# Rescheduling of the expert gate/up matmuls around the router stage of the last layer

A Trainium2 kernel in raw Bass, reviewed for correctness before it was run.

## The reference

~~~python
import numpy as np
import jax
import jax.numpy as jnp
def _softmax(x, axis=-1):
    return jax.nn.softmax(x, axis=axis)
def _gelu(x):
    return jax.nn.gelu(x, approximate=True)
def _silu(x):
    return jax.nn.silu(x)
def _sigmoid(x):
    return jax.nn.sigmoid(x)
def _layernorm(x, axis=-1, eps=1e-05):
    m = jnp.mean(x, axis=axis, keepdims=True)
    v = jnp.var(x, axis=axis, keepdims=True)
    return (x - m) / jnp.sqrt(v + eps)
def _scatter_add(tgt, idx, src, axis=0):
    return tgt.at[idx].add(src)
def _segment_sum(src, seg, n):
    return jax.ops.segment_sum(src, seg, n)
kernel_name = 'mk_seq_preln_d2_jaxref_r8_5cf0f2'
def setup_inputs(seed: int=0):
    np.random.seed(seed)
    _w = jnp.asarray
    def _L0_attn_setup():
        import jax, jax.numpy as jnp
        import numpy as np
        NUM_HEADS = 16
        WINDOW = 32
        LN_EPS = 1e-05
        key = jax.random.key(seed)
        k1, k2, k3 = jax.random.split(key, 3)
        B, L, D = (2, 256, 128)
        x = jax.random.normal(k1, (B, L, D), dtype=jnp.float32)
        w_qkv = jax.random.normal(k2, (3 * D, D), dtype=jnp.float32) * 0.02
        w_out = jax.random.normal(k3, (D, D), dtype=jnp.float32) * 0.02
        gamma = jnp.ones((D,), dtype=jnp.float32)
        beta = jnp.zeros((D,), dtype=jnp.float32)
        return {'x': x, 'w_qkv': w_qkv, 'w_out': w_out, 'gamma': gamma, 'beta': beta}
    _L0_attn_in = _L0_attn_setup()
    def _L0_ffn_setup():
        import jax, jax.numpy as jnp
        import numpy as np
        DIM = 128
        def _reference_tuple_inner(x, W_r, W_k, W_v, mu_r, mu_k):
            B, T, C = x.shape
            x_prev = jnp.concatenate([jnp.zeros((B, 1, C), x.dtype), x[:, :-1, :]], axis=1)
            xr = mu_r * x + (1.0 - mu_r) * x_prev
            xk = mu_k * x + (1.0 - mu_k) * x_prev
            r = jax.nn.sigmoid(jnp.einsum('btc,dc->btd', xr, W_r))
            k = jnp.einsum('btc,dc->btd', xk, W_k)
            k_act = jnp.square(jax.nn.relu(k))
            out = r * jnp.einsum('btc,dc->btd', k_act, W_v)
            new_state = x[:, -1, :]
            return (out, new_state)
        key = jax.random.key(seed)
        ks = jax.random.split(key, 6)
        B, T, C = (8, 256, DIM)
        x = jax.random.normal(ks[0], (B, T, C), dtype=jnp.float32)
        s = 1.0 / np.sqrt(C)
        W_r = jax.random.uniform(ks[1], (C, C), jnp.float32, -s, s)
        W_k = jax.random.uniform(ks[2], (C, C), jnp.float32, -s, s)
        W_v = jax.random.uniform(ks[3], (C, C), jnp.float32, -s, s)
        mu_r = jax.random.uniform(ks[4], (C,), jnp.float32)
        mu_k = jax.random.uniform(ks[5], (C,), jnp.float32)
        return {'x': x, 'W_r': W_r, 'W_k': W_k, 'W_v': W_v, 'mu_r': mu_r, 'mu_k': mu_k}
    _L0_ffn_in = _L0_ffn_setup()
    def _L1_attn_setup():
        import jax, jax.numpy as jnp
        import numpy as np
        DIM = 128
        NUM_HEADS = 16
        HEAD_DIM = DIM // NUM_HEADS
        SCALE = HEAD_DIM ** (-0.5)
        def alibi_slopes(num_heads):
            x = (2 ** 8) ** (1.0 / num_heads)
            return jnp.array([1.0 / x ** (i + 1) for i in range(num_heads)], dtype=jnp.float32)
        key = jax.random.key(seed)
        ks = jax.random.split(key, 6)
        B, N = (2, 256)
        x = jax.random.normal(ks[0], (B, N, DIM), dtype=jnp.float32)
        s = DIM ** (-0.5)
        Wq = jax.random.normal(ks[1], (DIM, DIM), dtype=jnp.float32) * s
        Wk = jax.random.normal(ks[2], (DIM, DIM), dtype=jnp.float32) * s
        Wv = jax.random.normal(ks[3], (DIM, DIM), dtype=jnp.float32) * s
        Wp = jax.random.normal(ks[4], (DIM, DIM), dtype=jnp.float32) * s
        bp = jnp.zeros((DIM,), dtype=jnp.float32)
        return {'x': x, 'Wq': Wq, 'Wk': Wk, 'Wv': Wv, 'Wp': Wp, 'bp': bp}
    _L1_attn_in = _L1_attn_setup()
    def _L1_ffn_setup():
        import jax, jax.numpy as jnp
        import numpy as np
        E = 16
        G = 4
        EPG = E // G
        K = 4
        TOPK_GROUP = 2
        PER_GROUP_K = K // TOPK_GROUP
        def _route(xf, router_w, correction_bias):
            S = xf.shape[0]
            logits = xf @ router_w.T
            scores = jax.nn.sigmoid(logits)
            sb = scores + correction_bias
            grp_top = jax.lax.top_k(sb.reshape(S, G, EPG), PER_GROUP_K)[0]
            group_scores = grp_top.sum(axis=-1)
            _, group_idx = jax.lax.top_k(group_scores, TOPK_GROUP)
            group_mask = jnp.zeros((S, G), sb.dtype).at[jnp.arange(S)[:, None], group_idx].set(1.0)
            score_mask = jnp.broadcast_to(group_mask[:, :, None], (S, G, EPG)).reshape(S, E)
            masked = jnp.where(score_mask > 0, sb, -jnp.inf)
            _, topk_idx = jax.lax.top_k(masked, K)
            w = jnp.take_along_axis(scores, topk_idx, axis=1)
            w = w / (w.sum(axis=-1, keepdims=True) + 1e-20)
            return (topk_idx, w, scores)
        key = jax.random.key(seed)
        ks = jax.random.split(key, 9)
        B, T, C, H, HS = (2, 128, 128, 32, 256)
        std = 0.02
        return {'x': jax.random.normal(ks[0], (B, T, C), jnp.float32), 'router_w': jax.random.normal(ks[1], (E, C), jnp.float32) * std, 'correction_bias': jnp.zeros((E,), jnp.float32), 'gate_w': jax.random.normal(ks[2], (E, C, H), jnp.float32) * std, 'up_w': jax.random.normal(ks[3], (E, C, H), jnp.float32) * std, 'down_w': jax.random.normal(ks[4], (E, H, C), jnp.float32) * std, 'shared_gate_w': jax.random.normal(ks[5], (HS, C), jnp.float32) * std, 'shared_up_w': jax.random.normal(ks[6], (HS, C), jnp.float32) * std, 'shared_down_w': jax.random.normal(ks[7], (C, HS), jnp.float32) * std}
    _L1_ffn_in = _L1_ffn_setup()
    _d = {'L0_attn_x': _L0_attn_in['x'], 'L0_attn_w_qkv': _L0_attn_in['w_qkv'], 'L0_attn_w_out': _L0_attn_in['w_out'], 'L0_attn_gamma': _L0_attn_in['gamma'], 'L0_attn_beta': _L0_attn_in['beta'], 'L0_ffn_W_r': _L0_ffn_in['W_r'], 'L0_ffn_W_k': _L0_ffn_in['W_k'], 'L0_ffn_W_v': _L0_ffn_in['W_v'], 'L0_ffn_mu_r': _L0_ffn_in['mu_r'], 'L0_ffn_mu_k': _L0_ffn_in['mu_k'], 'L1_attn_Wq': _L1_attn_in['Wq'], 'L1_attn_Wk': _L1_attn_in['Wk'], 'L1_attn_Wv': _L1_attn_in['Wv'], 'L1_attn_Wp': _L1_attn_in['Wp'], 'L1_attn_bp': _L1_attn_in['bp'], 'L1_ffn_router_w': _L1_ffn_in['router_w'], 'L1_ffn_correction_bias': _L1_ffn_in['correction_bias'], 'L1_ffn_gate_w': _L1_ffn_in['gate_w'], 'L1_ffn_up_w': _L1_ffn_in['up_w'], 'L1_ffn_down_w': _L1_ffn_in['down_w'], 'L1_ffn_shared_gate_w': _L1_ffn_in['shared_gate_w'], 'L1_ffn_shared_up_w': _L1_ffn_in['shared_up_w'], 'L1_ffn_shared_down_w': _L1_ffn_in['shared_down_w']}
    _x0 = _d['L0_attn_x']
    _d['L0_attn_x'] = jax.random.normal(jax.random.fold_in(jax.random.key(seed), 1), (1, 2048, 128), dtype=_x0.dtype)
    del _x0
    return _d
def reference(L0_attn_x, L0_attn_w_qkv, L0_attn_w_out, L0_attn_gamma, L0_attn_beta, L0_ffn_W_r, L0_ffn_W_k, L0_ffn_W_v, L0_ffn_mu_r, L0_ffn_mu_k, L1_attn_Wq, L1_attn_Wk, L1_attn_Wv, L1_attn_Wp, L1_attn_bp, L1_ffn_router_w, L1_ffn_correction_bias, L1_ffn_gate_w, L1_ffn_up_w, L1_ffn_down_w, L1_ffn_shared_gate_w, L1_ffn_shared_up_w, L1_ffn_shared_down_w):
    def _L0_attn_ref(x, w_qkv, w_out, gamma, beta):
        import jax, jax.numpy as jnp
        import numpy as np
        NUM_HEADS = 16
        WINDOW = 32
        LN_EPS = 1e-05
        B, L, D = x.shape
        H = NUM_HEADS
        HD = D // H
        residual = x
        mu = jnp.mean(x, axis=-1, keepdims=True)
        var = jnp.mean(jnp.square(x - mu), axis=-1, keepdims=True)
        xn = (x - mu) * jax.lax.rsqrt(var + LN_EPS) * gamma + beta
        qkv = jnp.einsum('bld,ed->ble', xn, w_qkv).reshape(B, L, 3, H, HD)
        qkv = jnp.transpose(qkv, (2, 0, 3, 1, 4))
        q, k, v = (qkv[0], qkv[1], qkv[2])
        scores = jnp.einsum('bhqd,bhkd->bhqk', q, k) / jnp.sqrt(jnp.float32(HD))
        idx = jnp.arange(L)
        band = jnp.abs(idx[:, None] - idx[None, :]) <= WINDOW // 2
        scores = jnp.where(band[None, None], scores, -jnp.inf)
        attn = jax.nn.softmax(scores, axis=-1)
        out = jnp.einsum('bhqk,bhkd->bhqd', attn, v)
        out = jnp.transpose(out, (0, 2, 1, 3)).reshape(B, L, D)
        return residual + jnp.einsum('bld,ed->ble', out, w_out)
    def _L0_ffn_ref(x, W_r, W_k, W_v, mu_r, mu_k):
        import jax, jax.numpy as jnp
        import numpy as np
        DIM = 128
        def _reference_tuple_inner(x, W_r, W_k, W_v, mu_r, mu_k):
            B, T, C = x.shape
            x_prev = jnp.concatenate([jnp.zeros((B, 1, C), x.dtype), x[:, :-1, :]], axis=1)
            xr = mu_r * x + (1.0 - mu_r) * x_prev
            xk = mu_k * x + (1.0 - mu_k) * x_prev
            r = jax.nn.sigmoid(jnp.einsum('btc,dc->btd', xr, W_r))
            k = jnp.einsum('btc,dc->btd', xk, W_k)
            k_act = jnp.square(jax.nn.relu(k))
            out = r * jnp.einsum('btc,dc->btd', k_act, W_v)
            new_state = x[:, -1, :]
            return (out, new_state)
        return _reference_tuple_inner(x, W_r, W_k, W_v, mu_r, mu_k)[0]
    def _L1_attn_ref(x, Wq, Wk, Wv, Wp, bp):
        import jax, jax.numpy as jnp
        import numpy as np
        DIM = 128
        NUM_HEADS = 16
        HEAD_DIM = DIM // NUM_HEADS
        SCALE = HEAD_DIM ** (-0.5)
        def alibi_slopes(num_heads):
            x = (2 ** 8) ** (1.0 / num_heads)
            return jnp.array([1.0 / x ** (i + 1) for i in range(num_heads)], dtype=jnp.float32)
        B, N, C = x.shape
        H, D = (NUM_HEADS, HEAD_DIM)
        q = (x @ Wq.T).reshape(B, N, H, D).transpose(0, 2, 1, 3)
        k = (x @ Wk.T).reshape(B, N, H, D).transpose(0, 2, 1, 3)
        v = (x @ Wv.T).reshape(B, N, H, D).transpose(0, 2, 1, 3)
        rel = (jnp.arange(N)[None, :] - jnp.arange(N)[:, None]).astype(jnp.float32)
        bias = alibi_slopes(H)[:, None, None] * rel
        score = jnp.einsum('bhnd,bhmd->bhnm', q, k) / SCALE + bias[None]
        attn = jax.nn.softmax(score, axis=-1)
        out = jnp.einsum('bhnm,bhmd->bhnd', attn, v)
        out = out.transpose(0, 2, 1, 3).reshape(B, N, C)
        return out @ Wp.T + bp
    def _L1_ffn_ref(x, router_w, correction_bias, gate_w, up_w, down_w, shared_gate_w, shared_up_w, shared_down_w):
        import jax, jax.numpy as jnp
        import numpy as np
        E = 16
        G = 4
        EPG = E // G
        K = 4
        TOPK_GROUP = 2
        PER_GROUP_K = K // TOPK_GROUP
        def _route(xf, router_w, correction_bias):
            S = xf.shape[0]
            logits = xf @ router_w.T
            scores = jax.nn.sigmoid(logits)
            sb = scores + correction_bias
            grp_top = jax.lax.top_k(sb.reshape(S, G, EPG), PER_GROUP_K)[0]
            group_scores = grp_top.sum(axis=-1)
            _, group_idx = jax.lax.top_k(group_scores, TOPK_GROUP)
            group_mask = jnp.zeros((S, G), sb.dtype).at[jnp.arange(S)[:, None], group_idx].set(1.0)
            score_mask = jnp.broadcast_to(group_mask[:, :, None], (S, G, EPG)).reshape(S, E)
            masked = jnp.where(score_mask > 0, sb, -jnp.inf)
            _, topk_idx = jax.lax.top_k(masked, K)
            w = jnp.take_along_axis(scores, topk_idx, axis=1)
            w = w / (w.sum(axis=-1, keepdims=True) + 1e-20)
            return (topk_idx, w, scores)
        B, T, C = x.shape
        S = B * T
        xf = x.reshape(S, C)
        sg = xf @ shared_gate_w.T
        su = xf @ shared_up_w.T
        shared_out = jax.nn.silu(sg) * su @ shared_down_w.T
        topk_idx, w, _scores = _route(xf, router_w, correction_bias)
        combine = jnp.zeros((S, E), xf.dtype).at[jnp.arange(S)[:, None], topk_idx].add(w)
        g = jnp.einsum('sc,ech->esh', xf, gate_w)
        u = jnp.einsum('sc,ech->esh', xf, up_w)
        h = jax.nn.silu(g) * u
        hw = h * combine.T[:, :, None]
        routed = jnp.einsum('esh,ehc->sc', hw, down_w)
        return (shared_out + routed).reshape(B, T, C)
    x = L0_attn_x
    x = x + _L0_attn_ref(_layernorm(x, axis=-1), L0_attn_w_qkv, L0_attn_w_out, L0_attn_gamma, L0_attn_beta)
    x = x + _L0_ffn_ref(_layernorm(x, axis=-1), L0_ffn_W_r, L0_ffn_W_k, L0_ffn_W_v, L0_ffn_mu_r, L0_ffn_mu_k)
    x = x + _L1_attn_ref(_layernorm(x, axis=-1), L1_attn_Wq, L1_attn_Wk, L1_attn_Wv, L1_attn_Wp, L1_attn_bp)
    x = x + _L1_ffn_ref(_layernorm(x, axis=-1), L1_ffn_router_w, L1_ffn_correction_bias, L1_ffn_gate_w, L1_ffn_up_w, L1_ffn_down_w, L1_ffn_shared_gate_w, L1_ffn_shared_up_w, L1_ffn_shared_down_w)
    return x
_drawn_inputs = setup_inputs
def setup_inputs(seed=0):
    import zlib
    import numpy as np
    out = dict(_drawn_inputs(seed))
    spreads = {'L0_attn_gamma': (1.0, 0.6),
     'L0_attn_beta': (0.0, 0.8),
     'L1_attn_bp': (0.0, 0.1),
     'L1_ffn_correction_bias': (0.0, 0.8)}
    factors = {'L0_attn_w_qkv': 6.679,
     'L0_attn_w_out': 6.66,
     'L0_ffn_W_r': 3.68,
     'L0_ffn_mu_r': 7.345,
     'L1_ffn_router_w': 8.0,
     'L1_ffn_gate_w': 8.0,
     'L1_ffn_up_w': 8.0,
     'L1_ffn_down_w': 8.0,
     'L1_ffn_shared_gate_w': 8.0,
     'L1_ffn_shared_up_w': 8.0,
     'L1_ffn_shared_down_w': 8.0}
    for name, (base, spread) in spreads.items():
        noise = np.random.default_rng([zlib.crc32(name.encode()), seed]).standard_normal(out[name].shape)
        drawn = base * np.exp(spread * noise) if base else spread * noise
        out[name] = jnp.asarray(drawn.astype(out[name].dtype))
    for name, factor in factors.items():
        out[name] = (out[name] * factor).astype(out[name].dtype)
    return out
~~~

## The kernel before

This version passed the check below.

Parts that the change does not touch are left out, as marked.

~~~python
from contextlib import ExitStack
import concourse.bass as bass
import numpy as np
from concourse import mybir
F32 = mybir.dt.float32
BF16 = mybir.dt.bfloat16
U32 = mybir.dt.uint32
ALU = mybir.AluOpType
ACT = mybir.ActivationFunctionType
AX = mybir.AxisListType
P = 128
T, C = 2048, 128
NT = T // P
H, HD = 16, 8
PAD = 16
CHUNK = 512
NC = T // CHUNK
TPC = CHUNK // P
EPS = 1e-5
HIGH, MID, LOW = range(3)
PAIRS = [(HIGH, HIGH), (HIGH, MID), (HIGH, LOW), (MID, HIGH), (MID, MID), (LOW, HIGH)]
RUNS = [[(0, 3, HIGH, 0), (3, 2, MID, 0), (5, 1, LOW, 0)], [(0, 3, HIGH, 1), (3, 2, HIGH, 1), (5, 1, HIGH, 0)]]
ROW_BIAS = HD * len(PAIRS)
ROW_MAX = ROW_BIAS + 3
ROW_PAD = ROW_MAX + 3
KR = 96
WK = PAD + T + PAD
HALF = 16
QB = P - 2 * HALF
NB = -(-T // QB)
G = 4
HG = H // G
VC = HD + 1
SECOND_HALF = (PAD + T // 2 - P) // QB + 1
ADD_LAG, STAT_LAG, NORM_LAG, TURN_LAG, KEEP_LAG = 3, 6, 7, 10, 9
FIRST_UNIT = list(range(0, 32, 2)) + list(range(1, 32, 2))
MASKED = -1e30
A_BANKS = (0, 1, 7)
LAST_BANKS = (4, 5, 0, 1)
E, TOPK, EG, TOPG, HE, HS = 16, 4, 4, 2, 32, 256
MT_R = E * HE // P
MT_S = HS // P
MT = MT_R + MT_S
EARLY = 14
MT_ORDER = list(range(MT_R, MT)) + list(range(MT_R))
class Count:
    def __init__(self, eng, sem, base=0):
        self.eng, self.sem, self.n = eng, sem, base
    def up(self, ins):
        ins.then_inc(self.sem, 1)
        self.n = self.n + 1
    def settle(self):
        self.eng.wait_ge(self.sem, self.n)
def build(nc, a, out):
    ctx = ExitStack()
    with ctx:
        def sb(name, shape, dt=F32):
            return ctx.enter_context(nc.sbuf_tensor(name, shape, dt))
        def sem(name):
            return ctx.enter_context(nc.semaphore(name))
        QA = sb("QA", [P, H, T], BF16)
        KA = sb("KA", [P, H, WK], BF16)
        X = sb("X", [P, NT, C])
        big = sb("big", [P, G * T])
        OT = big[:, :].rearrange("p (g n) -> p g n", g=G)
        q_parts = big[:, 0:3 * T // 2].bitcast(BF16).rearrange("p (i n) -> p i n", i=3)
        k_parts = big[:, 3 * T // 2:3 * (T + WK) // 2].bitcast(BF16).rearrange("p (i n) -> p i n", i=3)
        V = sb("V", [P, NB, H, VC])
        V1 = V[:, 0:NT, :, :]
        ring = sb("ring", [P, 8 * CHUNK + 64])
        PR = ring[:, 0:8 * CHUNK].rearrange("p (b n) -> p b n", b=8)
        XT = ring[:, 0:WK]
        xhat = ring[:, WK:WK + 2 * CHUNK].rearrange("p (b t c) -> p b t c", b=2, t=TPC)
        resid = ring[:, WK + 2 * CHUNK:WK + 4 * CHUNK].rearrange("p (b n) -> p b n", b=2)
        masked = ring[0:QB, 4 * CHUNK:8 * CHUNK].rearrange("p (b h n) -> p b h n", b=G, h=HG)
        vflat = V[:, :, :, :].rearrange("p a b c -> p (a b c)")
        mix = vflat[:, 0:6 * CHUNK].rearrange("p (b n) -> p b n", b=6)
        On = vflat[:, 0:2 * C].rearrange("p (b c) -> p b c", b=2)
        OnT = vflat[:, 2 * C:4 * C].rearrange("p (b c) -> p b c", b=2)
        wqkv = [sb("wqkv0", [P, 3 * C]), sb("wqkv1", [P, 3 * C])]
        wo = [sb("wo0", [P, C]), sb("wo1", [P, C])]
        wmix = sb("wmix", [P, 3, C])
        vecs = sb("vecs", [P, 6])
        GAMMA, BETA, MU_R, MU_K, OM_R, OM_K = (vecs[:, i:i + 1] for i in range(6))
        ident = sb("ident", [P, P])
        identb = sb("identb", [P, P], BF16)
        maskA = sb("maskA", [QB, P])
        maskB = sb("maskB", [P, HG, QB], BF16)
        bp = sb("bp", [P, C])
        half = sb("half", [P, TPC])
        stats = sb("stats", [P, TPC, 6])
        mv = sb("mv", [P, NT, 2])
        rs = sb("rs", [P, NT])
        rs1 = sb("rs1", [P, NT])
        tmp4 = sb("tmp4", [P, 3, NT])
        shift = rs1
        rawmax = sb("rawmax", [P, 2, 32])
        block_max = rawmax[0:QB, :, :].rearrange("p a b -> p (a b)")[:, 0:3 * H].rearrange("p (b h) -> p b h", b=3)
        rowmax = sb("rowmax", [P, 16])
        negres = sb("negres", [P, 16])
        mparts = sb("mparts", [P, P], BF16)
        zero16 = sb("zero16", [P, 16])
        minus_max = sb("minus_max", [P, 16])
        mrow = sb("mrow", [48, P], BF16)
        rz = sb("rz", [P, 2, H])
        qaf = QA[:, :, :].rearrange("p h n -> p (h n)").bitcast(F32)
        gate = qaf[:, 0:512]
        upw = qaf[:, 512:1024]
        down = qaf[:, 1024:1536].rearrange("p (m c) -> p m c", m=MT_R)
        sgate = qaf[:, 1536:1792]
        sup = qaf[:, 1792:2048]
        sdown = qaf[:, 2048:2304].rearrange("p (m c) -> p m c", m=MT_S)
        router = qaf[:, 2304:2320]
        cbias = qaf[:, 2320:2336]
        spread = qaf[:, 2336:2336 + 256].bitcast(BF16).rearrange("p (m n) -> p m n", m=MT_R)
        combT = qaf[:, 2600:2600 + T // 2].bitcast(BF16)
        silu = qaf[:, 3700:3700 + 2 * CHUNK].rearrange("p (b n) -> p b n", b=2)
        hid = qaf[:, 4800:4800 + 3 * MT * CHUNK].rearrange("p (b m n) -> p b m n", b=3, m=MT)
        kaf = KA[:, :, :].rearrange("p h n -> p (h n)").bitcast(F32)
        rt = kaf[:, 0:16 * NT * E].rearrange("p (b t e) -> p b t e", b=16, t=NT)
        pre = kaf[:, 10 * NT * E:16 * NT * E].rearrange("p (b t e) -> p b t e", b=3, t=NT)
        combp = kaf[:, 16 * NT * E:16 * NT * E + NT * 24].bitcast(BF16).rearrange("p (t i) -> p t i", t=NT)
        ps = ctx.enter_context(nc.psum_tensor("ps", [P, 8, CHUNK], F32))
        q_kept = nc.dram_tensor("q_kept", [3, HD, H, T], BF16).ap()
        k_kept = nc.dram_tensor("k_kept", [3, HD, H, WK], BF16).ap()
        x_d = a["x"].rearrange("(c t p) n -> c p t n", c=NC, p=P)
        out_d = out.rearrange("(c t p) n -> c p t n", c=NC, p=P)
        x_in = [sem(f"x_in{c}") for c in range(NC)]
        w_in = sem("w_in")
        w2_in = sem("w2_in")
        bp_added = sem("bp_added")
        ones_ready = sem("ones_ready")
        om_ready = sem("om_ready")
        x_ready = [None] + [sem(f"x_ready{n}") for n in (1, 2, 3)]
        stats_ready = [sem(f"stats_ready{n}") for n in range(4)]
        rstd_ready = [sem(f"rstd_ready{n}") for n in range(4)]
        xhat_ready = [sem(f"xhat_ready{n}") for n in range(4)]
        turned = [sem(f"turned{n}") for n in range(4)]
        xt_ready = [sem(f"xt_ready{n}") for n in range(4)]
        dve = sem("dve")
        pool = sem("pool")
        resid_in_x = sem("resid_in_x")
        L = range(2)
        qk_made = [sem(f"qk_made{n}") for n in L]
        high_ready = [sem(f"high_ready{n}") for n in L]
        resid_ready = [sem(f"resid_ready{n}") for n in L]
        mid_ready = [sem(f"mid_ready{n}") for n in L]
        low_ready = [sem(f"low_ready{n}") for n in L]
        v_made = [sem(f"v_made{n}") for n in L]
        v_ready = [sem(f"v_ready{n}") for n in L]
        parts_kept = [sem(f"parts_kept{n}") for n in L]
        rows_in = [sem(f"rows_in{n}") for n in L]
        first_in = sem("first_in")
        qk_in = [[sem(f"qk_in{n}_{g}") for g in range(G)] for n in L]
        zeroed = [sem(f"zeroed{n}") for n in L]
        a_made = [sem(f"a_made{n}") for n in L]
        a_read = [sem(f"a_read{n}") for n in L]
        mparts_ready = [sem(f"mparts_ready{n}") for n in L]
        mid_max = [sem(f"mid_max{n}") for n in L]
        rowmax_ready = sem("rowmax_ready")
        mt_made = [sem(f"mt_made{n}") for n in L]
        mrow_ready = [sem(f"mrow_ready{n}") for n in L]
        mrow_in = [sem(f"mrow_in{n}") for n in L]
        b_made = [sem(f"b_made{n}") for n in L]
        exp_done = [sem(f"exp_done{n}") for n in L]
        pv_done = [sem(f"pv_done{n}") for n in L]
        o_kept = [sem(f"o_kept{n}") for n in L]
        o_turned = [sem(f"o_turned{n}") for n in L]
        on_ready = [sem(f"on_ready{n}") for n in L]
        on_turned = [sem(f"on_turned{n}") for n in L]
        ont_ready = [sem(f"ont_ready{n}") for n in L]
        proj_made = [sem(f"proj_made{n}") for n in L]
        mixed = sem("mixed")
        rk_made = sem("rk_made")
        sig_ready = sem("sig_ready")
        relu_ready = sem("relu_ready")
        kact_ready = sem("kact_ready")
        vm_made = sem("vm_made")
        logits_made = sem("logits_made")
        scores_ready = sem("scores_ready")
        comb_ready = sem("comb_ready")
        comb_turned = sem("comb_turned")
        combT_ready = sem("combT_ready")
        g_made = sem("g_made")
        u_made = sem("u_made")
        silu_ready = sem("silu_ready")
        gu_ready = sem("gu_ready")
        cb_made = sem("cb_made")
        hid_ready = sem("hid_ready")
        down_made = sem("down_made")
        y_ready = sem("y_ready")
        stored = sem("stored")
        block = ctx.enter_context(nc.Block())
        def part(s, i, c):
            first = c * CHUNK + s * PAD
            return (q_parts, k_parts)[s][:, i, first:first + CHUNK]
        @block.sync
        def _(sp):
            def weight(dst, src, s=w_in):
                sp.dma_start(dst, src).then_inc(s, 16)
            sp.dma_start(X[:, 0:TPC, :], x_d[0]).then_inc(x_in[0], 16)
            weight(ident[:, :], a["ident"])
            weight(vecs[:, 0:4], a["vecs"])
            weight(wqkv[0][:, :], a["wqkv0"])
            for c in range(1, NC):
                sp.dma_start(X[:, c * TPC:(c + 1) * TPC, :], x_d[c]).then_inc(x_in[c], 16)
            weight(identb[:, :], a["identb"], w2_in)
            weight(maskA[:, :], a["maskA"], w2_in)
            weight(maskB[:, :, :], a["maskB"], w2_in)
            weight(wo[0][:, :], a["wo0"], w2_in)
            weight(wmix[:, :, :], a["wmix"], w2_in)
            weight(wqkv[1][:, :], a["wqkv1"], w2_in)
            weight(wo[1][:, :], a["wo1"], w2_in)
            weight(bp[:, :], a["bp_rows"], w2_in)
            def operands(n):
                if n == 1:
                    sp.wait_ge(b_made[0], NB * HG)
                    sp.wait_ge(mrow_in[0], 48 * NB)
                if n == 0:
                    sp.dma_start(QA[ROW_BIAS:ROW_BIAS + 3, :, :], a["ones"][:, :, 0:T]).then_inc(rows_in[n], 16)
                    sp.dma_start(QA[ROW_MAX:KR, :, :], a["zeros"][:, :, 0:T]).then_inc(rows_in[n], 16)
                    sp.dma_start(KA[ROW_PAD:KR, :, :], a["zeros"][0:KR - ROW_PAD]).then_inc(rows_in[n], 16)
                    sp.dma_start(KA[ROW_MAX:ROW_MAX + 3, :, :], a["ones"]).then_inc(rows_in[n], 16)
                else:
                    sp.dma_start(QA[ROW_MAX:ROW_MAX + 3, :, :], a["zeros"][0:3, :, 0:T]).then_inc(rows_in[n], 16)
                sp.dma_start(KA[ROW_BIAS:ROW_BIAS + 3, :, :], a[f"kbias{n}"]).then_inc(rows_in[n], 16)
                for c in range(NC):
                    for s in range(2):
                        sp.wait_ge(high_ready[n], 2 * c + s + 1)
# ... lines 230 to 292 left out
        def _(pe):
# ... lines 294 to 391 left out
            LEAD = 4
# ... lines 393 to 396 left out
                    if g == 3 and 1 <= i <= NB:
                        pe.wait_ge(mparts_ready[0], i)
                        if i >= 2:
                            pe.wait_ge(mrow_ready[0], i - 1)
                        pe.transpose(ps[:, 6, :].bitcast(BF16)[0:48, 0:QB], mparts[0:QB, 0:48],
                                     identb[0:QB, 0:QB]).then_inc(mt_made[0], 1)
                    if LEAD <= i < NB + LEAD:
                        b_scores(i - LEAD, g)
                    k = HG * (i - LEAD) + g - 1
                    if 0 <= k < HG * NB:
                        sums(k // HG, k % HG)
            pe.wait_ge(o_kept[0], NB)
            def receptance_keys(c):
                pe.wait_ge(mixed, 2 * c + 1)
                if c == 0:
                    pe.wait_ge(x_ready[1], NT)
                else:
                    pe.wait_ge(sig_ready, c)
                for i in range(TPC):
                    mm = pe.matmul(ps[:, 0, i * P:(i + 1) * P], mix[:, 0, i * P:(i + 1) * P], wmix[:, 0, :],
                                   start=True, stop=True)
                mm.then_inc(rk_made, 1)
                pe.wait_ge(mixed, 2 * c + 2)
                if c >= 1:
                    pe.wait_ge(relu_ready, c)
                pe.matmul(ps[:, 1, :], wmix[:, 1, :], mix[:, 1, :], start=True, stop=True).then_inc(rk_made, 1)
            for j in range(NT + TURN_LAG - TPC):
                project(0, j)
                if j >= TURN_LAG and (j - TURN_LAG) % TPC == 0:
                    turn_xhat(1, (j - TURN_LAG) // TPC, (6, 7))
            receptance_keys(0)
            turn_xhat(1, NC - 1, (6, 7))
            for c in range(NC + 2):
                if c < NC:
                    pe.wait_ge(kact_ready, c + 1)
                    if c >= 1:
                        pe.wait_ge(x_ready[2], c)
                    for i in range(TPC):
                        mm = pe.matmul(ps[:, 4, i * P:(i + 1) * P], mix[:, 3, i * P:(i + 1) * P], wmix[:, 2, :],
                                       start=True, stop=True)
                    mm.then_inc(vm_made, 1)
                if c + 1 < NC:
                    receptance_keys(c + 1)
                if 1 <= c <= NC:
                    turn_xhat(2, c - 1, (6, 7))
                if c >= 2:
                    qk(1, c - 2)
            pe.wait_ge(x_ready[2], NC)
            pe.wait_ge(low_ready[1], 2 * NC)
            def a_tile(u, g, k, hh, qt, half_, q0):
                n = u * 32 + k
                if not isinstance(n, int) or n >= 2:
                    pe.wait_ge(a_read[1], n - 1)
                h = g * HG + hh
                for i in range(2):
                    k0 = PAD + half_ * 1024 + i * CHUNK
                    mm = pe.matmul(ps[:, 2 * (k % 2) + i, :], QA[0:KR, h, bass.ds(q0 + qt * P, P)],
                                   KA[0:KR, h, k0:k0 + CHUNK], start=True, stop=True)
                mm.then_inc(a_made[1], 1)
            def b_tile(u, g, kt, hh, q0, last):
                n = (u * NT + kt) * HG + hh
                if last and hh >= 2 and kt == 0:
                    pe.wait_ge(a_read[1], NC * G * 32)
                elif last and kt >= 1:
                    pe.wait_ge(exp_done[1], n - 3)
                elif not isinstance(n, int) or n >= 2:
                    pe.wait_ge(exp_done[1], n - 1)
                h = g * HG + hh
                bank = LAST_BANKS[hh] if last else 4 + hh % 2
                pe.matmul(ps[:, bank, :], KA[0:KR, h, PAD + kt * P:PAD + (kt + 1) * P],
                          QA[0:KR, h, bass.ds(q0, CHUNK)], start=True, stop=True).then_inc(b_made[1], 1)
            def sum_tile(u, g, kt):
                pe.wait_ge(exp_done[1], (u * NT + kt + 1) * HG)
                if kt == 0:
                    pe.wait_ge(o_kept[1], u + 1)
                for hh in range(HG):
                    mm = pe.matmul(ps[32 * hh:32 * hh + VC, 6, :], V1[:, kt, g * HG + hh, :],
                                   PR[:, (kt % 2) * HG + hh, :], start=(kt == 0), stop=(kt == NT - 1),
                                   skip_group_check=True)
                mm.then_inc(pv_done[1], 1)
            def turn_maxima(u):
                pe.wait_ge(mparts_ready[1], u + 1)
                if not isinstance(u, int) or u >= 1:
                    pe.wait_ge(mrow_ready[1], u)
                pe.transpose(ps[:, 7, :].bitcast(BF16)[:, 0:P], mparts[:, :], identb[:, :]).then_inc(mt_made[1], 1)
            A_ALL = [(hh, qt, hf) for hh in range(HG) for qt in range(4) for hf in range(2)]
            AHEAD, TURN_AT = 8, 13
            def unit(qc, g, blocks, final=False):
                u = qc * G + g
                q0 = qc * CHUNK
                def a_next(k):
                    s = AHEAD + k
                    g2 = g + 1 + s // 32
                    over = g2 >= G
                    if final and over:
                        return
                    a_tile(u + 1 + s // 32, g2 % G, s % 32, *A_ALL[s % 32], q0 + (CHUNK if over else 0))
                for kt in blocks:
                    if kt == 0:
                        pe.wait_ge(mrow_in[1], 16 * HG * (u + 1))
                    last = final and g == G - 1
                    b_tile(u, g, kt, 0, q0, last)
                    b_tile(u, g, kt, 1, q0, last)
                    a_next(2 * kt)
                    a_next(2 * kt + 1)
                    b_tile(u, g, kt, 2, q0, last)
                    b_tile(u, g, kt, 3, q0, last)
                    if kt >= 1:
                        sum_tile(u, g, kt - 1)
                    elif not isinstance(u, int) or u >= 1:
                        sum_tile(u - 1, (g - 1) % G, NT - 1)
                    if kt == TURN_AT and not (final and g == G - 1):
                        turn_maxima(u + 1)
            pe.wait_ge(rows_in[1], 32)
            pe.wait_ge(first_in, 16 * 2 * len(PAIRS))
            for k, tile in enumerate(FIRST_UNIT):
                if k == 16:
                    pe.wait_ge(qk_in[1][0], 16 * 2 * len(PAIRS))
                a_tile(0, 0, k, *A_ALL[tile], 0)
                if k < NT:
                    values(1, [k])
            pe.wait_ge(v_ready[1], NT // 4)
            pe.wait_ge(xt_ready[2], NC)
            pe.wait_ge(ones_ready, 1)
            pe.wait_ge(qk_in[1][1], 16 * 6)
            for s in range(AHEAD):
                if s == 4:
                    turn_maxima(0)
                a_tile(1, 1, s, *A_ALL[s], 0)
            for g in range(2, G):
                pe.wait_ge(qk_in[1][g], 16 * 6)
            unit(0, 0, range(1))
            with pe.Fori(0, NC - 1) as qc:
                unit(qc, 0, range(1, NT))
                for g in range(1, G):
                    unit(qc, g, range(NT))
                unit(qc + 1, 0, range(1), False)
            unit(NC - 1, 0, range(1, NT), True)
            for g in range(1, G):
                unit(NC - 1, g, range(NT), True)
            sum_tile(NC * G - 1, G - 1, NT - 1)
            def gate_up(c, i):
                k, m = c * MT + i, MT_ORDER[i]
                cols = XT[:, PAD + c * CHUNK:PAD + (c + 1) * CHUNK]
                wg = gate[:, m * P:(m + 1) * P] if m < MT_R else sgate[:, (m - MT_R) * P:(m - MT_R + 1) * P]
                wu = upw[:, m * P:(m + 1) * P] if m < MT_R else sup[:, (m - MT_R) * P:(m - MT_R + 1) * P]
                if k >= 2:
                    pe.wait_ge(silu_ready, k - 1)
                pe.matmul(ps[:, k % 2, :], wg, cols, start=True, stop=True).then_inc(g_made, 1)
                if k >= 2:
                    pe.wait_ge(gu_ready, k - 1)
                pe.matmul(ps[:, 2 + k % 2, :], wu, cols, start=True, stop=True).then_inc(u_made, 1)
            def comb_rows(c, m):
                k = c * MT_R + m
                if k >= 2:
                    pe.wait_ge(hid_ready, k - 1)
                pe.matmul(ps[:, 4 + 2 * (k % 2), :], spread[:, m, :], combT[:, c * CHUNK:(c + 1) * CHUNK],
                          start=True, stop=True).then_inc(cb_made, 1)
            def down_proj(c):
                pe.wait_ge(hid_ready, (c + 1) * MT_R)
                if c >= 2:
                    pe.wait_ge(y_ready, c - 1)
                for i in range(TPC):
                    for m in range(MT):
                        wd = down[:, m, :] if m < MT_R else sdown[:, m - MT_R, :]
                        mm = pe.matmul(ps[:, 5 + 2 * (c % 2), i * P:(i + 1) * P], hid[:, c % 3, m, i * P:(i + 1) * P],
                                       wd, start=(m == 0), stop=(m == MT - 1))
                    if i == TPC - 1:
                        mm.then_inc(down_made, 1)
                    if c + 1 < NC:
                        comb_rows(c + 1, i)
            def logits(tiles):
                for j in tiles:
                    mm = pe.matmul(ps[:, 5, j * E:(j + 1) * E], XT[:, PAD + j * P:PAD + (j + 1) * P], router,
                                   start=True, stop=True)
                mm.then_inc(logits_made, 1)
            pe.wait_ge(o_kept[1], NC * G + 1)
            for j in range(NT + TURN_LAG - TPC):
                project(1, j)
                if j >= TURN_LAG and (j - TURN_LAG) % TPC == 0:
                    turn_xhat(3, (j - TURN_LAG) // TPC, (6, 7))
            pe.wait_ge(w_in, 16 * 12)
            pe.wait_ge(x_ready[3], NT)
            pe.wait_ge(xt_ready[3], NC - 1)
            logits(range(NT - TPC))
            gate_up(0, 0)
            gate_up(0, 1)
            turn_xhat(3, NC - 1, (6, 7))
            pe.wait_ge(xt_ready[3], NC)
            logits(range(NT - TPC, NT))
            for k in range(2, EARLY):
                gate_up(k // MT, k % MT)
            pe.wait_ge(comb_ready, 1)
            for j in range(NT):
                bank = ps[:, 6 + j // 8, :].bitcast(BF16)
                mm = pe.transpose(bank[0:48, j % 8 * P:(j % 8 + 1) * P], combp[:, j, :], identb[:, :])
            mm.then_inc(comb_turned, 1)
            pe.wait_ge(combT_ready, 2)
            for m in range(MT_R):
                comb_rows(0, m)
                k = EARLY + m
                gate_up(k // MT, k % MT)
            for c in range(NC):
                down_proj(c)
                if c == 0:
                    for i in range(MT):
                        gate_up(3, i)
        @block.scalar
        def _(act):
            def keep_xt(n, c, banks):
                act.wait_ge(turned[n], c + 1)
                dst = XT[:, PAD + c * CHUNK:PAD + (c + 1) * CHUNK]
                src = ps[:, banks[c % 2], :]
                if n == 0:
                    act.activation(dst, src, ACT.Identity, bias=BETA, scale=GAMMA).then_inc(xt_ready[n], 1)
                else:
                    act.activation(dst, src, ACT.Copy).then_inc(xt_ready[n], 1)
            def normalise(n, c):
                act.wait_ge(rstd_ready[n], c + 1)
                if c >= 2:
                    act.wait_ge(turned[n], c - 1)
                for i in range(TPC):
                    t = c * TPC + i
                    ins = act.activation(xhat[:, c % 2, i, :], X[:, t, :], ACT.Identity, bias=shift[:, t:t + 1],
                                         scale=rs[:, t:t + 1])
                ins.then_inc(xhat_ready[n], 1)
            def high_part(n, c, s):
                act.wait_ge(qk_made[n], 2 * c + s + 1)
                act.activation(part(s, HIGH, c), ps[:, 2 + s, :], ACT.Copy)\
                   .then_inc(high_ready[n], 1)
            def mid_part(n, c, s):
                act.wait_ge(resid_ready[n], 2 * c + s + 1)
                act.activation(part(s, MID, c), resid[:, s, :], ACT.Copy)\
                   .then_inc(mid_ready[n], 1)
            def split_parts(n, c):
                high_part(n, c, 0)
                high_part(n, c, 1)
                mid_part(n, c, 0)
                mid_part(n, c, 1)
            def keep_values(n, k):
                blocks = NB if n == 0 else NT
                act.wait_ge(v_made[n], k + 1)
                n4 = min(4, blocks - 4 * k)
                for b in range(4 * k, 4 * k + n4):
                    nk = min(P, WK - b * QB) if n == 0 else P
                    ins = act.activation(V[0:nk, b, :, 0:HD],
                                         ps[0:nk, 4 + k % 2, b % 4 * P:(b % 4 + 1) * P].rearrange("p (h d) -> p h d", h=H),
                                         ACT.Copy)
                ins.then_inc(v_ready[n], 1)
            act.wait_ge(w_in, 16 * 3)
            keep_xt(0, 0, (0, 1))
            keep_xt(0, 1, (0, 1))
            for c in range(NC):
                high_part(0, c, 0)
                high_part(0, c, 1)
                if c + 2 < NC:
                    keep_xt(0, c + 2, (0, 1))
                mid_part(0, c, 0)
                mid_part(0, c, 1)
            for k in range(-(-NB // 4)):
                keep_values(0, k)
            act.wait_ge(v_made[0], -(-NB // 4))
            act.wait_ge(low_ready[0], 2 * NC)
            act.wait_ge(parts_kept[0], 2 * NC * 16)
            def exps(t, g):
                act.wait_ge(b_made[0], t * HG + g + 1)
                if not isinstance(t, int) or t >= 1:
                    act.wait_ge(pv_done[0], t * HG + g - HG + 1)
                act.activation(PR[:, g, 0:HG * QB], ps[:, 2 + g % 2, 0:HG * QB], ACT.Exp, scale=HD ** -0.5)\
                   .then_inc(exp_done[0], 1)
            def keep_sums(t, par, nq=QB):
                act.wait_ge(pv_done[0], (t + 1) * HG)
                act.activation(OT[:, :, bass.ds(t * QB, nq)],
                               ps[:, 4 + par, 0:G * QB].rearrange("p (g n) -> p g n", g=G)[:, :, 0:nq],
                               ACT.Copy).then_inc(o_kept[0], 1)
            for g in range(G):
                exps(0, g)
            with act.Fori(1, NB - 1, 2) as t:
                for d in range(2):
                    exps(t + d, 0)
                    exps(t + d, 1)
                    keep_sums(t + (d - 1), d)
                    exps(t + d, 2)
                    exps(t + d, 3)
            exps(NB - 1, 0)
            exps(NB - 1, 1)
            keep_sums(NB - 2, NB % 2)
            exps(NB - 1, 2)
            exps(NB - 1, 3)
            keep_sums(NB - 1, (NB - 1) % 2, T - (NB - 1) * QB)
            def turn_back(n, j):
                act.wait_ge(on_turned[n], j + 1)
                if j >= 2:
                    act.wait_ge(proj_made[n], j - 1)
                act.activation(OnT[:, j % 2, :], ps[:, 2 + j % 2, 0:P], ACT.Copy).then_inc(ont_ready[n], 1)
            def gates(c):
                act.wait_ge(rk_made, 2 * c + 1)
                if c >= 1:
                    act.wait_ge(x_ready[2], c)
                act.activation(mix[:, 4, :], ps[:, 0, :], ACT.Sigmoid).then_inc(sig_ready, 1)
                act.wait_ge(rk_made, 2 * c + 2)
                if c >= 1:
                    act.wait_ge(kact_ready, c)
                act.activation(mix[:, 2, :], ps[:, 1, :], ACT.Relu).then_inc(relu_ready, 1)
            for j in range(NT + KEEP_LAG - TPC):
                if j < NT:
                    turn_back(0, j)
                if j >= NORM_LAG and (j - NORM_LAG) % TPC == 0 and j - NORM_LAG < NT:
                    normalise(1, (j - NORM_LAG) // TPC)
                if j >= KEEP_LAG and (j - KEEP_LAG) % TPC == 0:
                    keep_xt(1, (j - KEEP_LAG) // TPC, (6, 7))
            gates(0)
            keep_xt(1, NC - 1, (6, 7))
            for c in range(NC + 2):
                if 1 <= c < NC:
                    gates(c)
                if 1 <= c <= NC:
                    normalise(2, c - 1)
                    act.wait_ge(mixed, 2 * min(c + 1, NC))
                    keep_xt(2, c - 1, (6, 7))
                if c >= 2:
                    split_parts(1, c - 2)
            act.wait_ge(x_ready[2], NC)
            for k in range(NT // 4):
                keep_values(1, k)
            act.wait_ge(v_made[1], NT // 4)
            act.wait_ge(low_ready[1], 2 * NC)
            act.wait_ge(parts_kept[1], 2 * NC * 16)
            def exp_round(r, first=False, last=False):
                for b in range(8):
                    act.wait_ge(b_made[1], r * 8 + b + 1)
                    if b % 4 == 0 and not first:
                        act.wait_ge(pv_done[1], r * 2 + b // 4 - 1)
                    bank = LAST_BANKS[b % HG] if last else 4 + b % 2
                    act.activation(PR[:, b, :], ps[:, bank, :], ACT.Exp, scale=HD ** 0.5)\
                       .then_inc(exp_done[1], 1)
            exp_round(0, first=True)
            with act.Fori(1, (NC * G - 1) * NT // 2) as r:
                exp_round(r)
            with act.Fori((NC * G - 1) * NT // 2, NC * G * NT // 2) as r:
                exp_round(r, last=True)
            for j in range(NT + KEEP_LAG - TPC + 1):
                if j < NT:
                    turn_back(1, j)
                if j >= NORM_LAG and (j - NORM_LAG) % TPC == 0 and j - NORM_LAG < NT:
                    normalise(3, (j - NORM_LAG) // TPC)
                if j >= KEEP_LAG and (j - KEEP_LAG) % TPC == 0:
                    keep_xt(3, (j - KEEP_LAG) // TPC, (6, 7))
            act.wait_ge(logits_made, 2)
            act.activation(rt[:, 0, :, :], ps[:, 5, 0:NT * E].rearrange("p (t e) -> p t e", t=NT), ACT.Sigmoid)\
               .then_inc(scores_ready, 1)
            for k in range(NC * MT):
                act.wait_ge(g_made, k + 1)
                if k >= 2:
                    act.wait_ge(gu_ready, k - 1)
                act.activation(silu[:, k % 2, :], ps[:, k % 2, :], ACT.Silu).then_inc(silu_ready, 1)
                if k == EARLY - 1:
                    act.wait_ge(comb_turned, 1)
                    act.wait_ge(zeroed[1], 1)
                    for i in range(2):
                        act.activation(combT[0:48, i * 1024:(i + 1) * 1024], ps[0:48, 6 + i, :].bitcast(BF16),
                                       ACT.Copy).then_inc(combT_ready, 1)
        @block.vector
        def _(v):
            chain = Count(v, dve)
            def stat(n, c):
                t0 = c * TPC
                for i in range(TPC):
                    if n in (1, 3):
                        v.wait_ge(x_ready[n], t0 + i + 1)
                    chain.up(v.bn_stats(stats[:, i, :], X[:, t0 + i, :]))
                chain.settle()
                for i in range(TPC):
                    ins = v.bn_aggr(mv[:, t0 + i, :], stats[:, i, :])
                    if i < TPC - 1:
                        chain.up(ins)
# ... lines 773 to 966 left out
            S, SB, TOP, CMP, MASK, SEL, W, TMP = (rt[:, i] for i in range(8))
            TOP8 = TOP[:, :, 0:8]
            gv = lambda x: x.rearrange("p t (g e) -> p (t g) e", g=EG)
            GS = rt[:, 8].rearrange("p t e -> p (t e)")
# ... lines 971 to 1057 left out
            def weight_units(c, beside=0):
                for i in range(MT_R):
# ... lines 1060 to 1063 left out
                    if i < beside:
                        hidden_units()
            while hidden.n < EARLY:
                hidden_units()
            weight_units(0, MT_R)
# ... lines 1069 to 1188 left out
def kernel(**inputs):
# ... lines 1190 to 1214 left out
    for name, v in arrays.items():
        v = _np.ascontiguousarray(v)
        given[f"in_{name}"] = v
        aps[name] = nc.dram_tensor(f"in_{name}", v.shape, _mybir.dt.from_np(v.dtype), kind="ExternalInput").ap()
    out = nc.dram_tensor("out", (T, C), _mybir.dt.from_np(_np.dtype("float32")), kind="ExternalOutput").ap()
# ... lines 1220 to 1223 left out
~~~

## The change

The change delays the gate and up projections of the final mixture layer until all router logits have been issued, so that routing can start sooner. It also sets the number of gate/up units that run ahead of the combine-weight transposes to twelve, which is two whole chunks. The remaining units are to be issued beside the combine-row matmuls and after the first down projection, as before.

~~~diff
--- before.py
+++ after.py
@@ -40,9 +40,9 @@
 E, TOPK, EG, TOPG, HE, HS = 16, 4, 4, 2, 32, 256
 MT_R = E * HE // P
 MT_S = HS // P
 MT = MT_R + MT_S
-EARLY = 14
+EARLY = 12
 MT_ORDER = list(range(MT_R, MT)) + list(range(MT_R))
 class Count:
     def __init__(self, eng, sem, base=0):
         self.eng, self.sem, self.n = eng, sem, base
@@ -578,14 +578,12 @@
             pe.wait_ge(w_in, 16 * 12)
             pe.wait_ge(x_ready[3], NT)
             pe.wait_ge(xt_ready[3], NC - 1)
             logits(range(NT - TPC))
-            gate_up(0, 0)
-            gate_up(0, 1)
             turn_xhat(3, NC - 1, (6, 7))
             pe.wait_ge(xt_ready[3], NC)
             logits(range(NT - TPC, NT))
-            for k in range(2, EARLY):
+            for k in range(EARLY):
                 gate_up(k // MT, k % MT)
             pe.wait_ge(comb_ready, 1)
             for j in range(NT):
                 bank = ps[:, 6 + j // 8, :].bitcast(BF16)
~~~

## The check

The check is the build for the chip, then a run in the instruction-level simulator with its race detector on. The run must end, and the outputs must be finite and agree with the reference within bounds. The ways it can end:

A. it passes
B. a data race: two accesses to the same memory (SBUF, PSUM or DRAM) that nothing orders, a PSUM bank conflict among them
C. a semaphore race: a wait that different increments can meet, or an increment or clear that is not ordered with a wait and can change what the wait sees
D. deadlock or hang: instructions wait on each other for ever, whether the build finds the cycle, the simulator stops, or the run times out
E. NaN or inf turns up in an output or on the way
F. wrong values: finite, but they differ from the reference by more than the check allows
G. a read of memory that was never written or still holds another tile's data, or an access out of bounds
H. the build refuses the kernel: no space, an operand or instruction that the hardware rules do not allow, or a check of the builder such as low-precision accumulation
I. the chip stops the program with an error

## The review, before the run

**Constants.** `MT_R` = 16·32/128 = 4, `MT_S` = 2, `MT` = 6 and `NC` = 4. There are therefore 24 gate/up units, k = 0..23. The scalar engine consumes all of them: `for k in range(NC * MT): act.wait_ge(g_made, k + 1)`.

**Units issued by the tensor engine (least trusted place).** Three places now issue `gate_up`:
- `for k in range(EARLY)` gives k = 0..11.
- The loop over `range(MT_R)` uses `k = EARLY + m`, which gives k = 12..15.
- After `down_proj(0)`, `gate_up(3, i)` for i = 0..5 gives k = 18..23, because k is `c * MT + i`.

Units 16 and 17, which are `gate_up(2, 4)` and `gate_up(2, 5)`, are never issued. With `EARLY = 14` the middle loop covered 14..17 and met 3·MT = 18 exactly. The literal 3 in `gate_up(3, i)` therefore depends on `EARLY + MT_R == 3 * MT`. Now 12 + 4 = 16.

**Semaphores at the gap.** After k = 15, `g_made` and `u_made` both stand at 16.
- ACT finishes `silu` for k = 15, so `silu_ready` reaches 16. It then waits at k = 16 for `g_made` >= 17.
- The next `gate_up` on PE is k = 18. Its first instruction is `pe.wait_ge(silu_ready, k - 1)`, which needs 17.
- Only the gate matmul after that wait can raise `g_made` to 17, and only ACT's k = 16 can raise `silu_ready` to 17.

PE and ACT wait on each other for ever. No other visible code increments either semaphore.

**Vector engine.** `while hidden.n < EARLY` leaves at least 12 units done, and `weight_units(0, MT_R)` adds four, giving 16. The next `hidden_units()` is unit 16, whose `silu` and up product never arrive. If the omitted code reaches that unit early, PE may already stall inside `down_proj(0)`, at a `comb_rows(1, i)` wait on `hid_ready`. The outcome is the same. If the omitted routing code runs more than 12 hidden units before `comb_ready`, the stall comes earlier still, since PE waits for `comb_ready` after unit 11.

**The moved units 0 and 1.** They write banks 0 and 2, then 1 and 3. Issuing them after `turn_xhat(3, NC - 1, (6, 7))` and the second `logits` only adds ordering, because those use banks 6/7 and 5. ACT waits `logits_made` >= 2 before its silu loop, and neither logits call depends on a silu. There is no new cycle here.

**XT reads.** The first group of logits follows `xt_ready[3]` >= NC - 1 and the last group follows >= NC. All gate/up units now follow the latter. Safe.

**Combine transposes.** ACT copies `combT` at `k == EARLY - 1` = 11, after `comb_turned`. PE issues those transposes after unit 11, so the two sides agree. `combT_ready` >= 2 guards the use of bank 6 by `comb_rows`. Safe.

**Buffer reuse.** The g banks and `silu` have two slots guarded by `silu_ready` and `gu_ready` at k - 1. The `hid` ring has three chunks. Indices still come from k, so the chunks 0 and 1 used by the first weight units are complete. No unordered pair turns up before the stall.

**Shapes, dtypes, numerics and space.** No operand, tile or access pattern changes. Nothing new can be refused at the build or read unwritten before the stall. Wrong values from the missing third-chunk shared-expert or routed columns would need the run to finish, and it cannot.

**Chances.** A 2%, B 1%, C 1%, D 94%, E 0%, F 1%, G 1%, H 0%, I 0%.

Forecast: D

## The result

The version deadlocked.

~~~text
DeadlockException: Deadlock detected!
simulate(): machine quiescent with 40 timeline(s) still parked — deadlock:
  core 0 I-431: parked on SemWait { wait: SyncWait { sync_type: semaphore, id: 215, ant_name: Some("y_ready"), wait_mode: sem_ge_imm, wait_value: Some(2), wait_reg: None }, receive_overhead_ns: 0 }
  core 0 I-6574: parked on DeviceAcquire { device: Engine { engine: PE, component: WAIT_STAGE }, role: OTHER, parts: DeviceParts { mask: 65535, mode: 0 } }
  core 0 I-6574: parked on SemWait { wait: SyncWait { sync_type: semaphore, id: 210, ant_name: Some("silu_ready"), wait_mode: sem_ge_imm, wait_value: Some(17), wait_reg: None }, receive_overhead_ns: 29 }
  core 0 I-6576: parked on DeviceAcquire { device: Engine { engine: PE, component: WAIT_STAGE }, role: OTHER, parts: DeviceParts { mask: 65535, mode: 0 } }
  core 0 I-6578: parked on DeviceAcquire { device: Engine { engine: PE, component: WAIT_STAGE }, role: OTHER, parts: DeviceParts { mask: 65535, mode: 0 } }
  core 0 I-6580: parked on DeviceAcquire { device: Engine { engine: PE, component: WAIT_STAGE }, role: OTHER, parts: DeviceParts { mask: 65535, mode: 0 } }
  core 0 I-6582: parked on DeviceAcquire { device: Engine { engine: PE, component: WAIT_STAGE }, role: OTHER, parts: DeviceParts { mask: 65535, mode: 0 } }
  core 0 I-6584: parked on DeviceAcquire { device: Engine { engine: PE, component: WAIT_STAGE }, role: OTHER, parts: DeviceParts { mask: 65535, mode: 0 } }
  core 0 I-6586: parked on DeviceAcquire { device: Engine { engine: PE, component: WAIT_STAGE }, role: OTHER, parts: DeviceParts { mask: 65535, mode: 0 } }
  core 0 I-6588: parked on DeviceAcquire { device: Engine { engine: PE, component: WAIT_STAGE }, role: OTHER, parts: DeviceParts { mask: 65535, mode: 0 } }
  core 0 I-6590: parked on DeviceAcquire { device: Engine { engine: PE, component: ISSUE_QUEUE }, role: OTHER, parts: DeviceParts { mask: 65535, mode: 0 } }
  core 0 I-7298: parked on SemWait { wait: SyncWait { sync_type: semaphore, id: 208, ant_name: Some("g_made"), wait_mode: sem_ge_imm, wait_value: Some(17), wait_reg: None }, receive_overhead_ns: 4 }
  core 0 I-9549: parked on SemWait { wait: SyncWait { sync_type: semaphore, id: 210, ant_name: Some("silu_ready"), wait_mode: sem_ge_imm, wait_value: Some(17), wait_reg: None }, receive_overhead_ns: 11 }
  core 0 I-9922: parked on SemWait { wait: SyncWait { sync_type: semaphore, id: 96, ant_name: Some("barrier_Pool_Activation_PE_DVE_SP_gather"), wait_mode: sem_ge_imm, wait_value: Some(4), wait_reg: None }, receive_overhead_ns: 8 }
  Core 0: ACT waits for PE, PE waits for ACT.
[cut]
~~~

## The repair

A later version passed the same check. Against the failing version:

~~~diff
--- before.py
+++ after.py
@@ -35,19 +35,19 @@
 ADD_LAG, STAT_LAG, NORM_LAG, TURN_LAG, KEEP_LAG = 3, 6, 7, 10, 9
 FIRST_UNIT = list(range(0, 32, 2)) + list(range(1, 32, 2))
 MASKED = -1e30
 A_BANKS = (0, 1, 7)
 LAST_BANKS = (4, 5, 0, 1)
 E, TOPK, EG, TOPG, HE, HS = 16, 4, 4, 2, 32, 256
 MT_R = E * HE // P
 MT_S = HS // P
 MT = MT_R + MT_S
-EARLY = 12
+EARLY = 14
 MT_ORDER = list(range(MT_R, MT)) + list(range(MT_R))
 class Count:
     def __init__(self, eng, sem, base=0):
         self.eng, self.sem, self.n = eng, sem, base
     def up(self, ins):
         ins.then_inc(self.sem, 1)
         self.n = self.n + 1
     def settle(self):
         self.eng.wait_ge(self.sem, self.n)
~~~

## Why

The fault is a count that no longer adds up. The last layer has NC·MT = 4·6 = 24 gate/up units, and the scalar engine takes all of them in order: `for k in range(NC * MT):` with `act.wait_ge(g_made, k + 1)`. The tensor engine issues them in three places:

- `for k in range(EARLY):` issues units 0 to 11, now that `EARLY = 12`.
- `k = EARLY + m`, over the four values of m, issues units 12 to 15.
- `gate_up(3, i)`, after `down_proj(0)`, issues units 18 to 23, because `k, m = c * MT + i, MT_ORDER[i]` with c = 3.

The last place starts at a literal chunk 3, unit 18. The first two end at EARLY + MT_R = 16. Units 16 and 17 are issued nowhere. The old value gave 14 + 4 = 18 and left no gap.

In tensor-engine code order, units 12 to 15 come first, then `down_proj(0)`, then `gate_up(3, 0)`. After unit 15, `g_made` has had 16 increments. Unit 18 opens with `pe.wait_ge(silu_ready, k - 1)`, a wait for 17, and its gate matmul, which would be the 17th increment of `g_made`, stands behind that wait.

In scalar-engine code order, the Silu activations of trips k = 0 to 15 come first and raise `silu_ready` to 16. Trip k = 16 then waits for `g_made` >= 17, and its activation, the 17th increment of `silu_ready`, stands behind that wait. Each engine holds the increment that the other needs.

The tool's lines match. I-6574, which also asks for the PE wait stage, is parked on `silu_ready` with `wait_value: Some(17)`. Among the tensor engine's waits that are printed, only unit 18 asks for that value. I-7298 is parked on `g_made` with `wait_value: Some(17)`, which is scalar trip k = 16. The summary says `ACT waits for PE, PE waits for ACT.`

The other waits follow from this. The further PE instructions queue behind I-6574. I-9549 also waits for `silu_ready` >= 17, and fits the vector engine's unit 16, though the lines that would show it are left out. The wait on `y_ready` >= 2 and the barrier wait are downstream.

The repair is one line, `EARLY = 14`. The first two places then cover units 0 to 17, and the last covers 18 to 23. Before unit 18 the matmuls of units 16 and 17 have been issued, so scalar trip k = 16 can raise `silu_ready` to 17. This is a cure, not a silenced check: every unit that is consumed is issued again.

The repair keeps the moved units. `gate_up(0, 0)` and `gate_up(0, 1)` are still gone from between the two `logits` calls, and `for k in range(EARLY):` stays. That version passed, so the reordering did not cause the deadlock. The scalar engine's `if k == EARLY - 1:` and the vector engine's `while hidden.n < EARLY` follow the constant and agreed with the tensor engine at both values.

Another way would keep 12, issue every unit from `EARLY + MT_R` to the end after `down_proj(0)`, and let the vector engine's last `for i in range(MT):` loop of `hidden_units()` take the same units (not run). Whether the left-out vector code would accept that order is not settled. Nor does the run show whether anything after the stall was sound.

## On a chip

The hang would also occur on a chip, because the two waits in the code cannot be satisfied on any timing. The Trainium skill's page "Debugging Trainium Hangs" lists an unsatisfiable set of semaphore waits as a cause of kernel hangs, and by that page an execute that outlives its time limit returns `NRT_TIMEOUT` or status 1204. No chip run is shown.

## The review in hindsight

The review was right in letter and cause. The deciding step was to list the three places that issue `gate_up` with real unit numbers, and to set the total against the 24 trips of the scalar engine's loop. That exposed `EARLY + MT_R == 3 * MT` as the hidden condition. It then worked out both waits, `g_made` >= 17 and `silu_ready` >= 17, and both appear in the tool's message.

Two details were loose. It allowed that the tensor engine might stall earlier, inside `down_proj(0)` or before `comb_ready`. The message shows the tensor engine at the wait for 17, which belongs to unit 18, so `down_proj(0)` had been issued in full.

It also spoke of missing "shared-expert or routed columns". Units 16 and 17 are i = 4 and 5 of chunk 2, and `MT_ORDER` maps these to m = 2 and 3, which are both routed blocks. Neither detail touches the forecast.

## What to carry to other kernels

When a constant sets how much work runs ahead, list every loop that issues that work and write out its range with the new value. The ranges must tile the whole index space that the consumer walks, and a literal start such as `gate_up(3, i)` may hide a dependence on the old value. When the producer also waits on the consumer's progress, a gap as long as the allowed run-ahead (two units here) leaves each side waiting for the increment that the other holds. A shorter gap may instead let a later unit's increment satisfy the wait for the skipped one, so that the consumer reads the wrong slot.
